# A change to a kernel

A Trainium2 kernel in raw Bass. Each change is traced through the code before it is run; then its result is given, and at the end why.

## The inputs

From the reference program:

~~~python
kernel_name = 'mk_prb_d2_jaxref_r8_09b2d6'
~~~

The reference program's inputs, by name, type and shape:

~~~text
L0_attn_x: float32 [8, 512, 128]
L0_attn_norm_w: float32 [128]
L0_attn_Wq: float32 [128, 128]
L0_attn_Wk: float32 [128, 128]
L0_attn_Wv: float32 [128, 128]
L0_attn_Wqf: float32 [8, 16]
L0_attn_Wkf: float32 [8, 16]
L0_attn_Wout: float32 [256, 128]
L0_ffn_w1_w: float32 [512, 128]
L0_ffn_w1_s: float32 [512]
L0_ffn_w2_w: float32 [512, 128]
L0_ffn_w2_s: float32 [512]
L0_ffn_h1_w: float32 [512, 512]
L0_ffn_h1_s: float32 [512]
L0_ffn_h2_w: float32 [512, 512]
L0_ffn_h2_s: float32 [512]
L0_ffn_w3_w: float32 [128, 512]
L0_ffn_w3_s: float32 [128]
L1_attn_Wq: float32 [128, 128]
L1_attn_bq: float32 [128]
L1_attn_Wk: float32 [128, 128]
L1_attn_bk: float32 [128]
L1_attn_Wv: float32 [128, 128]
L1_attn_bv: float32 [128]
L1_attn_Wo: float32 [128, 128]
L1_attn_bo: float32 [128]
L1_attn_ln_gamma: float32 [128]
L1_attn_ln_beta: float32 [128]
L1_ffn_Wg: float32 [8, 128]
L1_ffn_W1: float32 [8, 128, 512]
L1_ffn_b1: float32 [8, 512]
L1_ffn_W2: float32 [8, 512, 128]
L1_ffn_b2: float32 [8, 128]
~~~

## The kernel

This version passes the check below. Parts that the changes do not touch are left out, as marked.

~~~python
from contextlib import ExitStack
import math
import concourse.bass as bass
from concourse import mybir
F32 = mybir.dt.float32
F32R = mybir.dt.float32r
BF16 = mybir.dt.bfloat16
I32 = mybir.dt.int32
U32 = mybir.dt.uint32
ALU = mybir.AluOpType
ACT = mybir.ActivationFunctionType
AX_X = mybir.AxisListType.X
P = 128
NB, T = 8, 512
FIRST, LAST = 0, NB - 1
NT = T // P
H, D = 16, 8
G, HG = 4, 4
ROWS = 32
FC = 4
E = 8
# ... lines 22 to 27 left out
SCALE = float(D) ** -0.5
TRI_AT = {0: 0, 1: 512, 3: 896, 2: 1024}
TRI_N = {j: T - P * j for j in range(NT)}
PROBS = 1280
SLIDE_AT = {j: WQ * j for j in range(NT)}
SLIDE_N = {j: min(WQ, T - P * j) for j in range(NT)}
SLOTS = 4
LOW = 2 * NT * WQ
SENT, PLACED = 3 * 16, HG * 16
SETUP_LOADS, FIRST_LOADS, LATER_LOADS, EXPERT_LOADS = 5, 10, 21, 2
ROUTING = 6
K2 = 2
ROW = P + 2
STRIDE = NB * T + P
TILES = NB * T // P + E - 1
AFTER = E * STRIDE
# ... lines 44 to 49 stand in the diff
    return [f"{tag}{h}{u}" for h in range(H) for u in "ab"]
GROUP = 10
PAIRS = G * GROUP
LIN_UNITS, CMAX_UNITS, CAUSAL_UNITS = tri_units("lin"), tri_units("cmax"), tri_units("causal")
SMAX_UNITS, SLIDE_UNITS = slide_units("smax"), slide_units("slide")
HALF = PAIRS // 2
AHEAD, LEAD = 12, 8
def maxima(before):
    sliding = [("smax", n) for n in range(len(SMAX_UNITS))]
    return sliding[:AHEAD] + [("cmax", n) for n in range(PAIRS)] + sliding[AHEAD:] if before else sliding
def scores_by(before, d):
    if not before:
        return 8 + (PAIRS - 8) * d // (len(SMAX_UNITS) - 1)
    return LEAD * d // AHEAD if d < AHEAD else LEAD + 61 * (d + 1 - AHEAD) // 60
def third_at(before):
    return 8 if before else 0
def turned_by(d):
    return {AHEAD + HALF + 2: 0, AHEAD + PAIRS + 2: 1}.get(d)
# ... lines 68 to 70 left out
def pairs_order(before):
    units, a = [], 0
    def score(a):
        n = a % PAIRS
        if a < PAIRS:
            return [LIN_UNITS[n]] + ([f"rows{LIN}_{LIN_TURN[n]}"] if n in LIN_TURN else [])
        return ([CAUSAL_UNITS[n]] if before else []) + ([f"rows{LIN}_2"] if n == 5 else []) + ([f"rows{LIN}_3"] if n == 15 else []) +\
            ([f"cols{LIN}"] if n == 21 else []) + ([f"rows{CAUSAL}_{CAUSAL_TURN[n]}"] if before and n in CAUSAL_TURN else []) +\
            (["slide_max"] if n == 31 else [])
    for d, (kind, n) in enumerate(maxima(before)):
        while a < scores_by(before, d):
            units += score(a)
            a += 1
        units += ["third_layer"] if d == third_at(before) else []
        units += [(SMAX_UNITS if kind == "smax" else CMAX_UNITS)[n]]
        units += ["prefix"] if d == 5 and before else []
        units += ["gatesT"] if (kind, n) == ("cmax", 7) else []
        units += [f"causal_max{turned_by(d)}"] if before and turned_by(d) is not None else []
    while a < 2 * PAIRS:
        units += score(a)
        a += 1
    return units
def slide_order(before, this, after):
    units = []
    for n in range(len(SLIDE_UNITS)):
# ... lines 96 to 104 left out
        units += [f"rows{SLIDE}_{SLIDE_TURN[n]}"] if n in SLIDE_TURN and this else []
    return units
def dense_order(this, after):
    units = ["h1_0"] if after else []
    units += [f"rows{SLIDE}_2"] if this else []
    units += ["h1_1", "v1", "h1_2"] if after else []
    units += [f"rows{SLIDE}_3"] if this else []
    units += ["h1_3"] if after else []
    units += [f"cols{SLIDE}"] if this else []
    units += ["h2_0"] if after else []
    units += ["mixed_first"] if this else []
    units += ["h2_1"] if after else []
    units += ["h2_2"] if after else []
    units += ["hT2", "k2", "q2", "xnT2", "v2", "logits"] if this else []
# ... lines 119 to 125 stand in the diff
        return [CAUSAL_UNITS[n]] + ([f"rows{CAUSAL}_{CAUSAL_TURN[n]}"] if n in CAUSAL_TURN else [])
    for n in range(PAIRS):
# ... lines 128 to 136 stand in the diff
TIMES = {"opening": 1, "first": 1, "steady": NB - 2, "last": 1, "tail": 1}
BANKS = 7
def units_of(before, this, after):
    if this:
        return pairs_order(before) + slide_order(before, this, after) + dense_order(this, after)
    return tail_order() if before else slide_order(before, this, after) + dense_order(this, after)
UNITS = {part: units_of(*has) for part, has in PARTS.items()}
def places_of(units):
    at, done, place = 0, [0] * BANKS, {}
    passed = "h1_1" if "h1_1" in units else f"cols{SLIDE}"
    for unit in units:
        at += -len(units) % BANKS if unit == passed else 0
        place[unit] = at % BANKS, done[at % BANKS]
# ... lines 150 to 153 left out
def units_in(part, bank):
    return sum(at == bank for at, _ in PLACE[part].values())
# ... lines 156 to 161 left out
SHAPES = {
    "x": (NB, T, P), "wq": (P, P), "wqT": (P, P), "wk": (P, P), "wv": (P, P), "wqfT": (16, P), "wkfT": (16, P),
# ... lines 164 to 170 left out
    "slot_q": (H, D, T), "slot_k": (H, D, T),
}
def build(nc, dram, out):
    with ExitStack() as ctx:
# ... lines 175 to 197 left out
        Q2, K2b = sb("Q2", [P, G, T], F32R), sb("K2", [P, H, T], F32R)
        V1, V2 = sb("V1", [P, NT, H, D + 1]), sb("V2", [P, NT, H, D + 1])
        probs = sb("probs", [P, SLOTS, 2 * PROBS])
        mx_c, mx_s = sb("mx_c", [P, 2, H * NT // 2]), sb("mx_s", [P, P])
        mrow_c, mrow_s = [sb(f"mrow_c{n}", [H * NT // 2, P], F32R) for n in range(2)], sb("mrow_s", [H * NT, P], F32R)
        ot = sb("ot", [P, 2, T])
        den, rden = sb("den", [P, NT, HG]), sb("rden", [P, NT, HG])
# ... lines 205 to 210 left out
        gatesT = sb("gatesT_s", [P, T])
# ... lines 212 to 219 left out
        with ExitStack() as early:
            Q1, QM, K1 = sb("Q1", [P, G, T], F32R, early), sb("QM", [P, G, T], F32R, early), sb("K1", [P, H, T], F32R, early)
# ... lines 222 to 229 left out
        late = h1T[:, :, :].rearrange("p c t -> p (c t)")
        tile_rows = late[:, 0:XB * ROW].rearrange("p (n c) -> p n c", c=ROW)
        tile_out = late[:, XB * ROW:XB * ROW + OB * P].rearrange("p (n c) -> p n c", c=P)
        tile_xT = late[:, XB * ROW + OB * P:XB * ROW + (OB + 2) * P].rearrange("p (n c) -> p n c", c=P)
        tile_b1 = late[:, XB * ROW + (OB + 2) * P:XB * ROW + (OB + 2) * P + WB * FC].rearrange("p (n c) -> p n c", c=FC)
# ... lines 235 to 240 left out
        heads = pb("heads")
        scratch = {n: nc.dram_tensor(f"slots_of_{n}", (H, ROWS, T), F32, kind="Internal").ap() for n in ("q1", "k1", "qm1", "q2", "k2")}
        sorted_rows = nc.dram_tensor("sorted_rows", (K2 * REGION, ROW), F32, kind="Internal").ap()
        counts = {
            "setup_weights": 0, "first_weights": 0, "masks_ready": 0, "later_weights": 0, "expert_weights": 0, "w3_scaled": 0,
            "cleared": 0, "slots_set": 0, "keys1_cleared": 0, "keys2_cleared": 0, "setup_pe": 0, "setup_dve": 0, "setup_done": 0,
            "x_loaded": 16, "stored": 16, "xa_ready": 1, "y_init": 1,
            "stats1": 1, "stats2": 1, "powered1": 2, "powered2": 2, "xn1": 1, "xn2": 1, "hrow1": 1, "hrow2": 1, "norm1_laps": 2, "norm2_laps": 2,
            "divided0": 2 * G, "divided1": G, "divided2": G, "choice_laps": 13,
            "hi_q1": 1, "hi_k1": 1, "hi_qm1": 1, "hi_q2": 1, "hi_k2": 1,
            "sent_q1": SENT, "sent_k1": SENT, "sent_qm1": SENT, "sent_q2": SENT, "sent_k2": SENT,
            "slots_q1": 16, "slots_k1": PLACED, "slots_qm1": 16, "slots_q2": 16, "slots_k2": PLACED, "placed_c": 2 * PLACED, "placed_s": PLACED,
            "masked0": H // 2, "masked1": H // 2, "masked2": H // 2, "slide_edge": H // 2, "slide_middle": H // 2,
# ... lines 254 to 260 stand in the diff
            counts[f"tile_loaded{n}"] = 0
        for n in range(OB):
            counts[f"tile_added{n}"] = 0
        for n in range(BANKS):
            counts[f"full{n}"] = counts[f"taken{n}"] = 0
        S = {name: ctx.enter_context(nc.semaphore(name)) for name in counts}
        def due(name, sequence, count):
            (b, ahead), each = sequence, counts[name]
            return b * each + (ahead * each + count)
        def in_bank(run, unit):
            part, b = run
            at, n = PLACE[part][unit]
            n += units_before(part, at)
            if part == "steady":
# ... lines 275 to 298 left out
        parts_of = {"q1": (Q2[:, 0, :], Q2[:, 1, :]), "qm1": (Q2[:, 2, :], Q2[:, 3, :]), "k1": (QM[:, 0, :], QM[:, 1, :]),
                    "q2": (Q2[:, 0, :], Q2[:, 1, :]), "k2": (Q2[:, 2, :], Q2[:, 3, :])}
        slots_to = {"q1": Q1, "qm1": QM, "k1": K1, "q2": Q2, "k2": K2b}
        @block.sync
        def _(sp):
            sp.dma_start(x_in[:, :, :], x_v[0]).then_inc(S["x_loaded"], 16)
            setup_loads = [(wqfT, dram["wqfT"]), (wkfT, dram["wkfT"]), (wqT, dram["wqT"]), (blocks, dram["blocks"]), (ident[:, :], dram["ident"])]
            for dst, src in setup_loads:
                sp.dma_start(dst, src).then_inc(S["setup_weights"], 16)
            first_loads = [(wq[:, :], dram["wq"]), (wk[:, :], dram["wk"]), (wv[:, :], dram["wv"]), (norm_w[:, :], dram["norm_w"]),
                           (w1T[:, :], dram["w1T"]), (w2T[:, :], dram["w2T"]), (s1[:, :], dram["s1"]), (s2[:, :], dram["s2"]),
                           (causal_f, dram["causal_neg"]), (slide_f, dram["slide_neg"])]
            for dst, src in first_loads:
                sp.dma_start(dst, src).then_inc(S["first_weights"], 16)
            assert (len(setup_loads), len(first_loads)) == (SETUP_LOADS, FIRST_LOADS)
            for name in scratch:
                sp.dma_start(scratch[name][:, 3 * D:4 * D, :], dram["slot_k" if name in ("k1", "k2") else "slot_q"]).then_inc(S["slots_set"], 16)
            sp.wait_ge(S["slots_set"], 16 * len(scratch))
            def set_keys(name, cleared, parts):
                sp.wait_ge(S[cleared], parts)
                for i in range(HG):
                    row = ROWS * i + 3 * D
                    sp.dma_start(slots_to[name][row:row + D, i:H:HG, :].bitcast(F32), scratch[name].rearrange("(g i) r t -> i r g t", i=HG)[i][3 * D:4 * D])\
                        .then_inc(S["slots_set"], 16)
            def send(name, part, slots):
# ... lines 324 to 337 stand in the diff
                send(name, halves[0], (0, 2) if name in ("k1", "k2") else (0, 1))
                sp.wait_ge(taken_sem(run, name), taken_at(run, name))
                send(name, halves[1], (1,) if name in ("k1", "k2") else (2,))
            def fetch_sent(sequence, name):
                sp.wait_ge(S[f"sent_{name}"], due(f"sent_{name}", sequence, SENT))
                fetch(name)
            def place_max(run, unit, mrow, to, sem):
                sp.wait_ge(taken_sem(run, unit), taken_at(run, unit))
                n = mrow.shape[0] // HG
                for i in range(HG):
                    row = ROWS * i + 3 * D
                    sp.dma_start(to[row:row + 1, :, :].rearrange("p g (n t) -> p (g n) t", t=P).bitcast(F32),
                                 mrow[n * i:n * (i + 1), :].bitcast(F32)).then_inc(S[sem], 16)
            def place_causal(run):
                for n in range(2):
                    place_max(run, f"causal_max{n}", mrow_c[n], Q2[:, G // 2 * n:G // 2 * (n + 1), :], "placed_c")
            def store(run, result_of):
                sp.wait_ge(taken_sem(run, "mixed_causal"), taken_at(run, "mixed_causal"))
                sp.dma_start(out_v[result_of], y[:, :, :]).then_inc(S["stored"], 16)
            def load_x(after_norm_of, which):
                sp.wait_ge(S["xa_ready"], due("xa_ready", after_norm_of, 1))
                sp.wait_ge(S["xn1"], due("xn1", after_norm_of, 1))
                sp.wait_ge(S["hrow1"], due("hrow1", after_norm_of, 1))
                sp.dma_start(x_in[:, :, :], x_v[which]).then_inc(S["x_loaded"], 16)
            def body(run, before, this, after):
# ... lines 363 to 368 left out
                    for name in ("q1", "k1", "qm1"):
                        split_and_send(run, (b, 1), name)
                if this and after:
                    load_x((b, 1), (b + 2) & (NB - 1))
                if before and this:
                    store(run, b - 1)
                if after:
                    if this:
                        sp.wait_ge(taken_sem(run, SLIDE_UNITS[-1]), taken_at(run, SLIDE_UNITS[-1]))
                    fetch_sent((b, 1), "k1")
                    fetch_sent((b, 1), "qm1")
                    fetch_sent((b, 1), "q1")
                if this:
# ... lines 382 to 392 stand in the diff
                sp.dma_start(W2[:, :, :, :].rearrange("p e c n -> p (e c) n"), dram["W2"].rearrange("e (c p) n -> p (e c) n", p=P))\
                    .then_inc(S["expert_weights"], 16)
            def load_tiles():
                sp.wait_ge(S["lists_ready"], 1)
                sp.wait_ge(S["rows_sent"], due("rows_sent", (LAST, 0), NT * K2 * 16))
# ... lines 398 to 403 stand in the diff
                    sp.dma_start(tile_rows[:, i % XB, :], sorted_rows[bass.ds(row, P), :]).then_inc(S[f"tile_loaded{i % XB}"], 16)
            sp.wait_ge(S["setup_done"], 1)
            set_keys("k1", "keys1_cleared", 2)
            load_x((0, 0), 1)
            body(("opening", -1), *PARTS["opening"])
            set_keys("k2", "keys2_cleared", 1)
            body(("first", FIRST), *PARTS["first"])
            for b in range(1, LAST):
                body(("steady", b), *PARTS["steady"])
            body(("last", LAST), *PARTS["last"])
            load_experts()
            tail()
            load_tiles()
            sp.wait_ge(S["stored"], 16 * NB)
            for n in range(OB):
                sp.wait_ge(S[f"tile_added{n}"], 16 * len(range(n, K2 * TILES, OB)))
        @block.tensor
        def _(pe):
# ... lines 422 to 451 left out
            def q_part(buf, h, a, n):
                return buf[:, h // HG, a:a + n]
# ... lines 454 to 459 left out
            def causal_max(run, n):
# ... lines 461 to 468 left out
                scores_into(run, CMAX_UNITS[n], parts)
# ... lines 470 to 484 left out
            def weigh(sequence, kind, g, other=None):
# ... lines 486 to 493 left out
                elif other:
                    pe.wait_ge(S[f"heads_copied{other[0]}"], due(f"heads_copied{other[0]}", other[1], G))
                starts, widths, head = (SLIDE_AT, SLIDE_N, NT * WQ) if kind == SLIDE else (TRI_AT, TRI_N, PROBS)
                for j in range(NT):
                    for i in range(HG):
                        at = head * (i % 2) + starts[j]
                        mm = pe.matmul(heads[ROWS * i:ROWS * i + D + 1, P * j:P * j + widths[j]],
                                       V[:, j, HG * g + i, :], slot_of(kind, 2 * g + i // 2)[:, at:at + widths[j]],
                                       start=(j == 0), stop=(j == NT - 1), skip_group_check=True)
                mm.then_inc(S[f"heads_out{kind}"], 1)
            def turn_heads(run, sequence, kind, g):
                pe.wait_ge(S[f"heads_copied{kind}"], due(f"heads_copied{kind}", sequence, g + 1))
                turn(run, f"rows{kind}_{g}", lambda t: ot[:, g % 2, t * P:(t + 1) * P])
            def turn_attn(run, kind):
                wait_taken(run, f"rows{kind}_{G - 1}")
# ... lines 509 to 512 left out
            def turn_causal_max(run, half):
                turn_max(run, f"causal_max{half}", mx_c[:, half, :], CMAX_UNITS[HALF * (half + 1) - 1])
            def causal(run, sequence, n):
                if n % HALF == 0:
                    pe.wait_ge(S["placed_c"], due("placed_c", sequence, PLACED * (n // HALF + 1)))
                tri_scores(run, CAUSAL_UNITS, K2b, Q2, n)
            def mix_causal(run):
                wait_taken(run, f"cols{CAUSAL}")
                to = to_bank(run, "mixed_causal")
                for t in range(NT):
                    o = to[:, t * P:(t + 1) * P]
                    pe.matmul(o, gatesT[:, t * P:(t + 1) * P], b2[:, :], start=True, stop=False)
# ... lines 525 to 551 left out
            def turn_gates(run, sequence):
                pe.wait_ge(S["gated"], due("gated", sequence, 1))
                turn(run, "gatesT", lambda t: gates[:, t, :], rows=E)
            def pairs_stage(run, before):
                _, b = run
# ... lines 557 to 580 left out
                pe.wait_ge(S["slots_k1"], due("slots_k1", now, PLACED))
                pe.wait_ge(S["slots_qm1"], due("slots_qm1", now, 16))
                a = 0
                for d, (kind, n) in enumerate(maxima(before)):
# ... lines 585 to 593 left out
                    if (kind, n) == ("cmax", 0):
                        pe.wait_ge(S["slots_k2"], due("slots_k2", previous, PLACED))
                        pe.wait_ge(S["slots_q2"], due("slots_q2", previous, 16))
# ... lines 597 to 601 left out
                    if before and turned_by(d) is not None:
                        turn_causal_max(run, turned_by(d))
# ... lines 604 to 606 left out
            def slide_stage(run, before, this, after):
                _, b = run
                now, nxt, previous = (b, 0), (b, 1), (b, -1)
                if this:
                    pe.wait_ge(S["placed_s"], due("placed_s", now, PLACED))
# ... lines 612 to 644 left out
            def dense_stage(run, this, after):
                _, b = run
# ... lines 647 to 678 left out
                if this:
# ... lines 680 to 682 left out
                        dense(run, "h2_2", h2T, hidden_b, 2, range(2, 3))
                    wait_taken(run, "hT2")
                    project(run, "k2", wk1[:, :], hT[:, :])
                    project(run, "q2", wq1[:, :], hT[:, :])
                    if after:
                        dense(run, "h2_2", h2T, hidden_b, 2, range(3, FC))
                    pe.wait_ge(S["xn2"], due("xn2", now, 1))
                    turn(run, "xnT2", lambda t: xn[:, t, :])
                    project_rows(run, "v2", hT, wv1[:, :])
                    wait_taken(run, "xnT2")
                    project_rows(run, "logits", xnT, wgT[:, :], E)
                if after:
                    dense(run, "h2_3", h2T, hidden_b, 3)
# ... lines 696 to 703 stand in the diff
                    if n in CAUSAL_WEIGH:
                        weigh(previous, CAUSAL, CAUSAL_WEIGH[n], (SLIDE, previous))
                    if n in CAUSAL_TURN:
                        turn_heads(run, previous, CAUSAL, CAUSAL_TURN[n])
                for n in range(PAIRS):
# ... lines 709 to 722 stand in the diff
                turn_heads(run, previous, CAUSAL, 3)
                turn_attn(run, CAUSAL)
                mix_causal(run)
            def tile_turn(i):
                pe.wait_ge(S[f"tile_loaded{i % XB}"], 16 * (i // XB + 1))
                pe.transpose(tile_xT_bank(i), tile_rows[:, i % XB, 0:P], ident[:, :]).then_inc(S["tile_turned"], 1)
            def tile_in(i):
                pe.wait_ge(S["tile_staged"], i + 1)
                pe.wait_ge(S["tile_xT_ready"], i + 1)
                if i >= 2:
                    pe.wait_ge(S["tile_gelu"], i - 1)
                for c in range(FC):
                    mm = pe.matmul(tile_hidden_bank(i)[:, c * P:(c + 1) * P], w_in[:, i % WB, c * P:(c + 1) * P], tile_xT[:, i % 2, :], start=True, stop=True)
# ... lines 736 to 764 left out
            pe.wait_ge(S["routing_set"], ROUTING)
            pe.wait_ge(S["slots_set"], 16 * (len(scratch) + 2 * HG))
# ... lines 767 to 769 left out
            for b in range(1, LAST):
# ... lines 771 to 773 left out
            pairs_stage(("last", LAST), True)
            slide_stage(("last", LAST), *PARTS["last"])
            dense_stage(("last", LAST), True, False)
            tail_stage(("tail", NB))
            for unit in UNITS["tail"][-BANKS:]:
                wait_taken(("tail", NB), unit)
            expert_tiles()
        @block.scalar
        def _(act):
# ... lines 783 to 799 left out
            def tri_unit(run, units, slot, n, func, scale, bias):
                half, u = n % 5 // 2, n % 5
                if u == 4:
                    to = slot.rearrange("p (h n) -> p h n", h=2)[:, :, 1024:PROBS]
                else:
                    to = slot[:, PROBS * half + 512 * (u % 2):PROBS * half + 512 * (u % 2 + 1)]
# ... lines 806 to 824 left out
            def causal_stage(run, before):
                _, b = run
# ... lines 827 to 835 left out
            def tail_stage(run):
                previous = (LAST, 0)
# ... lines 838 to 840 left out
            def slide_stage(run, before, this, after):
                _, b = run
# ... lines 843 to 860 left out
            def dense_stage(run, this, after):
                part, b = run
                now = (b, 0)
                if after:
# ... lines 865 to 868 left out
                    if this:
                        act.wait_ge(S["heads_out2"], due("heads_out2", now, G))
                    for c in range(2):
                        gelu(run, f"h2_{c}", hidden_c[c], sh2[:, c:c + 1])
                if this:
                    evacuate(run, "hT2", hT[:, :], ACT.Identity, scale=gamma[:, 0:1], bias=beta[:, 0:1]).then_inc(taken_sem(run, "hT2"), 1)
                    if after:
                        act.wait_ge(S["sent_q1"], due("sent_q1", (b, 1), SENT))
                        act.wait_ge(S["sent_qm1"], due("sent_qm1", (b, 1), SENT))
                    split_hi(run, now, "k2", bk1[:, 0:1])
                    split_hi(run, now, "q2", bq1[:, 0:1])
                    view = scratch["q2"].rearrange("h (s d) t -> s h d t", d=D)
                    high, low = parts_of["q2"]
# ... lines 882 to 886 left out
                    act.wait_ge(taken_sem(run, "q2"), taken_at(run, "q2"))
# ... lines 888 to 900 left out
            def weigh_tile(i):
# ... lines 902 to 904 left out
                act.activation(tile_out[:, i % OB, :], tile_out_bank(i), ACT.Identity, scale=tile_rows[:, i % XB, P:P + 1]).then_inc(S["tile_weighed"], 1)
# ... lines 906 to 925 left out
            for b in range(1, LAST):
# ... lines 927 to 930 left out
            linear_stage(("last", LAST), True)
            causal_stage(("last", LAST), True)
            slide_stage(("last", LAST), *PARTS["last"])
            dense_stage(("last", LAST), True, False)
            tail_stage(("tail", NB))
# ... lines 936 to 941 left out
        def _(pool):
# ... lines 943 to 984 left out
            def send_pad(n):
                pool.indirect_dma_start(out=sorted_rows, out_offset=bass.IndirectOffsetOnAxis(ap=pad_i[:, n:n + 1], axis=0),
                                        in_=pad_row[:, :], in_offset=None).then_inc(S["pads_sent"], 16)
            def add_tile(i):
                if i == 0:
                    pool.wait_ge(S["stored"], 16 * NB)
# ... lines 991 to 994 left out
                pool.indirect_dma_start(out=out.rearrange("b t d -> (b t) d"),
                                        out_offset=bass.IndirectOffsetOnAxis(ap=tile_rows[:, i % XB, P + 1:P + 2].bitcast(U32), axis=0),
                                        in_=tile_out[:, i % OB, :], in_offset=None, bounds_check=NB * T - 1, oob_is_err=False,
                                        compute_op=ALU.add).then_inc(S[f"tile_added{i % OB}"], 16)
            def body(run, before, this, after):
                _, b = run
                now, nxt, previous = (b, 0), (b, 1), (b, -1)
                for p in range(H // 2):
# ... lines 1003 to 1005 left out
                for p in range(H // 2):
# ... lines 1007 to 1010 left out
                for p in range(H // 2):
# ... lines 1012 to 1023 left out
            def set_routing():
                pool.iota(counted[:, 0:NT], [[P, NT]], base=0, channel_multiplier=1).then_inc(S["routing_set"], 1)
                pool.wait_ge(S["routing_set"], 1)
                pool.tensor_copy(token[:, :], counted[:, 0:NT]).then_inc(S["routing_set"], 1)
                pool.wait_ge(S["routing_set"], 2)
# ... lines 1029 to 1031 left out
                last.then_inc(S["routing_set"], 1)
                pool.wait_ge(S["routing_set"], 3)
                pool.tensor_copy(base0[:, :], counted[:, 0:K2 * E])
                pool.tensor_copy(base[:, :], counted[:, 0:K2 * E]).then_inc(S["routing_set"], 1)
                pool.wait_ge(S["routing_set"], 4)
# ... lines 1037 to 1040 left out
                pool.memset(ones[:, :], 1.0).then_inc(S["routing_set"], 1)
                pool.wait_ge(S["routing_set"], 5)
                pool.affine_select(out=before_p[:, :], in_=ones[:, :], compare_op=ALU.is_gt, fill=0.0, base=0,
                                   pattern=[[1, P]], channel_multiplier=-1).then_inc(S["routing_set"], 1)
                for k in range(K2):
                    region = sorted_rows[k * REGION + AFTER:(k + 1) * REGION, :].rearrange("(n p) c -> p n c", p=P)
                    for n in range(E):
                        pool.dma_start(region[:, n, :], pad_row[:, :]).then_inc(S["after_sent"], 16)
            pool.memset(K1[:, H // 2:H, :].bitcast(F32), 0.0).then_inc(S["keys1_cleared"], 1)
            pool.memset(V1[:, :, :, D:D + 1], 1.0)
            pool.memset(V2[:, :, :, D:D + 1], 1.0)
# ... lines 1052 to 1054 left out
            pool.memset(gatesT[:, :], 0.0)
            pool.memset(half_neg[:, :], -0.5).then_inc(S["cleared"], 1)
            pool.wait_ge(S["setup_done"], 1)
            power((0, 0), 1)
            add_input((0, 0))
            pool.memset(K2b[:, :, :].bitcast(F32), 0.0).then_inc(S["keys2_cleared"], 1)
            set_routing()
            pool.wait_ge(S["later_weights"], 16 * LATER_LOADS)
            pool.tensor_tensor(w3T[:, :, :], w3T[:, :, :], s3.unsqueeze(1).to_broadcast([P, FC, P]), ALU.mult).then_inc(S["w3_scaled"], 1)
            pool.wait_ge(S["masks_ready"], 1)
            body(("first", FIRST), *PARTS["first"])
            for b in range(1, LAST):
                body(("steady", b), *PARTS["steady"])
            body(("last", LAST), *PARTS["last"])
# ... lines 1069 to 1078 stand in the diff
        def _(dve):
            def lap(name, sequence, n, ins):
                ins.then_inc(S[name], 1)
                dve.wait_ge(S[name], due(name, sequence, n))
            def stats(sequence, nth, src, eps_inner):
                for t in range(NT):
                    last = dve.bn_stats(bn[:, t, :], src[:, t, :])
                lap(f"norm{nth}_laps", sequence, 1, last)
                for t in range(NT):
                    last = dve.bn_aggr(mv[:, t, :], bn[:, t, :])
                lap(f"norm{nth}_laps", sequence, 2, last)
                dve.tensor_scalar(pw[:, 0, :], mv[:, :, 1], EPS_LN, None, ALU.add)
                dve.tensor_scalar(pw[:, 1, :], mv[:, :, 1], 1.0 + eps_inner, eps_inner * EPS_LN, ALU.mult, ALU.add)\
                    .then_inc(S[f"stats{nth}"], 1)
# ... lines 1093 to 1113 left out
            def v_heads(bank):
                return bank[:, :].rearrange("p (n d) -> p n d", d=D)
# ... lines 1116 to 1122 left out
            def slide_max(run, n):
                h = n // 2
                def part(j, at):
                    to = (h % HG) * G * NT + (h // HG) * NT + j
                    return mx_s[:, to:to + 1], at, slide_neg[:, WIN if j == 0 else 0:WQ]
                row_max(run, SMAX_UNITS[n], [part(2, 0), part(3, WQ)] if n % 2 else [part(0, 0), part(1, WQ)])
            def causal_max(run, n):
                def part(h, j, at):
                    return to_of(h, j), at, causal_neg[:, T - P * (j + 1):T]
                def to_of(h, j):
                    g = h // HG
                    to = (h % HG) * (G // 2) * NT + g % 2 * NT + j
                    return mx_c[:, 2 * g // G, to:to + 1]
# ... lines 1136 to 1141 left out
                row_max(run, CMAX_UNITS[n], parts)
            def negate_max(run, unit, mrow):
                dve.wait_ge(full_sem(run, unit), full_at(run, unit))
                dve.tensor_scalar(mrow[:, :], bank_of(run, unit)[0:mrow.shape[0], 0:P], -1.0, None, ALU.mult).then_inc(taken_sem(run, unit), 1)
# ... lines 1146 to 1148 left out
            def divide_rows(run, sequence, kind, g):
                unit = f"rows{kind}_{g}"
                dve.wait_ge(full_sem(run, unit), full_at(run, unit))
                rows_in = bank_of(run, unit)[:, :].rearrange("p (t i r) -> p t i r", t=NT, r=ROWS)
                if kind == LIN:
                    lap("divided0", sequence, 2 * g + 1, dve.tensor_scalar(den[:, :, :], rows_in[:, :, :, D], EPS_LIN, None, ALU.add))
                    lap("divided0", sequence, 2 * g + 2, dve.reciprocal(rden[:, :, :], den[:, :, :]))
                else:
                    lap(f"divided{kind}", sequence, g + 1, dve.reciprocal(rden[:, :, :], rows_in[:, :, :, D]))
                to = attn[:, :, HG * D * g:HG * D * (g + 1)].rearrange("p t (i d) -> p t i d", d=D)
                dve.tensor_tensor(to, rows_in[:, :, :, 0:D], rden[:, :, :].unsqueeze(3).to_broadcast([P, NT, HG, D]), ALU.mult)\
# ... lines 1160 to 1205 left out
            def count_pads(run):
                dve.wait_ge(taken_sem(run, "prefix"), taken_at(run, "prefix"))
                dve.tensor_scalar(pad_i[:, :], base[:, :], lane[:, 0:1], None, ALU.add).then_inc(S["pads_counted"], 1)
            def list_tiles():
                def lap_list(n, ins):
                    ins.then_inc(S["list_laps"], 1)
                    dve.wait_ge(S["list_laps"], n)
                KE, KT, J = K2 * E, K2 * TILES, TILES - E + 2
                at = 0
                views = []
                for size in (KE, J, KT, KE * J, KE, K2 * E * E, KE, KE, KE, KT * E, KT, KT):
                    views.append(work[:, at:at + size])
                    at += size
                assert at <= WB * T
                n_rows, steps, tile_no, more, tiles, befores, starts, ends, jumps, done, expert, row = views
                def by_k(x):
                    return x.rearrange("p (k e) -> p k e", k=K2)
                dve.tensor_copy(tile_no, counted[:, :])
                lap_list(1, dve.tensor_tensor(n_rows, base[:, :], base0[:, :], ALU.subtract))
                lap_list(2, dve.tensor_scalar(steps, tile_no[:, 0:J], float(P), None, ALU.mult))
                lap_list(3, dve.tensor_tensor(more.rearrange("p (n j) -> p n j", j=J), n_rows.unsqueeze(2).to_broadcast([P, KE, J]),
                                              steps.unsqueeze(1).to_broadcast([P, KE, J]), ALU.is_gt))
                lap_list(4, dve.tensor_reduce(tiles, more.rearrange("p (n j) -> p n j", j=J), AX_X, ALU.add))
                four = befores.rearrange("p (k e j) -> p k e j", k=K2, j=E)
                lap_list(5, dve.tensor_tensor(four, by_k(tiles).unsqueeze(2).to_broadcast([P, K2, E, E]),
                                              earlier[:, :].rearrange("p (e j) -> p e j", j=E).unsqueeze(1).to_broadcast([P, K2, E, E]), ALU.mult))
                lap_list(6, dve.tensor_reduce(by_k(starts), four, AX_X, ALU.add))
                dve.tensor_tensor(ends, starts, tiles, ALU.add)
                lap_list(7, dve.tensor_scalar(jumps, tiles, -float(P), float(STRIDE), ALU.mult, ALU.add))
                past = done.rearrange("p (k i e) -> p k i e", k=K2, e=E)
                lap_list(8, dve.tensor_tensor(past, tile_no[:, 0:TILES].unsqueeze(1).unsqueeze(3).to_broadcast([P, K2, TILES, E]),
                                              by_k(ends).unsqueeze(2).to_broadcast([P, K2, TILES, E]), ALU.is_ge))
                lap_list(9, dve.tensor_reduce(by_k(expert), past, AX_X, ALU.add))
                lap_list(10, dve.tensor_scalar(expert, expert, float(E - 1), None, ALU.min))
                dve.tensor_copy(list_e[:, :], expert)
                lap_list(11, dve.tensor_tensor(past, past, by_k(jumps).unsqueeze(2).to_broadcast([P, K2, TILES, E]), ALU.mult))
                lap_list(12, dve.tensor_reduce(by_k(row), past, AX_X, ALU.add))
                lap_list(13, dve.scalar_tensor_tensor(out=row, in0=tile_no, scalar=float(P), in1=row, op0=ALU.mult, op1=ALU.add))
                lap_list(14, dve.tensor_scalar(row[:, TILES:KT], row[:, TILES:KT], float(REGION - P * TILES), None, ALU.add))
                lap_list(15, dve.tensor_copy(list_r[:, :], row))
                dve.sem_inc(S["lists_ready"], 1)
            def stage_tile(i):
                if i == 0:
                    dve.wait_ge(S["expert_weights"], 16 * EXPERT_LOADS)
                if i >= WB:
                    dve.wait_ge(S["tile_out_full"], i - WB + 1)
                e = dve.value_load(list_e[0:1, i:i + 1], min_val=0, max_val=E - 1)
                dve.tensor_copy(w_in[:, i % WB, :].unsqueeze(1), W1[:, bass.ds(e, 1), :])
                dve.tensor_copy(tile_b1[:, i % WB, :].unsqueeze(1), b1[:, :].rearrange("p (e c) -> p e c", c=FC)[:, bass.ds(e, 1), :])
                dve.tensor_copy(w_out[:, i % WB, :].unsqueeze(1), W2[:, :, :, :].rearrange("p e c n -> p e (c n)")[:, bass.ds(e, 1), :])\
                    .then_inc(S["tile_staged"], 1)
# ... lines 1257 to 1269 left out
            def take_gates(run):
                take(run, "gatesT", gatesT[0:E, :], lambda x: x[0:E, :])
            def pairs_stage(run, before, after):
                _, b = run
# ... lines 1274 to 1276 left out
                def beside_scores(a):
# ... lines 1278 to 1288 left out
                    if a == PAIRS + 31:
                        negate_max(run, "slide_max", mrow_s)
# ... lines 1291 to 1293 left out
                for d, (kind, n) in enumerate(maxima(before)):
# ... lines 1295 to 1308 left out
                    if before and turned_by(d) is not None:
                        negate_max(run, f"causal_max{turned_by(d)}", mrow_c[turned_by(d)])
# ... lines 1311 to 1313 left out
            def slide_stage(run, before, this, after):
                _, b = run
# ... lines 1316 to 1345 left out
                if this:
                    mask_middle(run, H // 2 - 1)
            def dense_stage(run, this, after):
                _, b = run
# ... lines 1350 to 1353 left out
                if after:
                    take(run, "v1", V1[:, :, :, 0:D].rearrange("p t h d -> p (t h) d"), v_heads)
                if this:
# ... lines 1357 to 1363 left out
                    stats(now, 2, x1, EPS_LN)
                    normalize(now, 2, x1)
                    split_lo(run, now, "k2", bk1[:, 0:1])
                    split_lo(run, now, "q2", bq1[:, 0:1])
                    take(run, "xnT2", xnT[:, :])
                    dve.wait_ge(full_sem(run, "v2"), full_at(run, "v2"))
                    dve.tensor_tensor(V2[:, :, :, 0:D], bank_of(run, "v2")[:, :].rearrange("p (t h d) -> p t h d", t=NT, d=D),
                                      bv1[:, :].rearrange("p (h d) -> p h d", d=D).unsqueeze(1).to_broadcast([P, NT, H, D]), ALU.add)\
                        .then_inc(taken_sem(run, "v2"), 1)
                    take(run, "logits", lg[:, :, :], lambda x: x[:, 0:NT * E].rearrange("p (t e) -> p t e", e=E))
                    shift_logits(run, now)
                    choose_experts(now)
            def tail_stage(run):
                previous = (LAST, 0)
# ... lines 1378 to 1383 stand in the diff
                        copy_heads(previous, CAUSAL, n // 10 - 1)
                    if n in CAUSAL_TURN:
                        divide_rows(run, previous, CAUSAL, CAUSAL_TURN[n])
                for n in range(PAIRS):
                    while a < tail_scores_by(n):
                        beside_scores(a)
                        a += 1
# ... lines 1391 to 1404 stand in the diff
                add_mixed(run, previous)
            dve.memset(heads[:, :], 0.0)
            dve.memset(mx_c[:, :], 0.0)
            dve.memset(mx_s[:, :], 0.0)
            dve.memset(K1[:, 0:H // 2, :].bitcast(F32), 0.0).then_inc(S["keys1_cleared"], 1)
            dve.wait_ge(S["setup_weights"], 16 * SETUP_LOADS)
            dve.wait_ge(S["setup_pe"], 1)
            dve.tensor_tensor(bdm, bank[0][:, 0:P], blocks, ALU.mult).then_inc(S["setup_dve"], 1)
            dve.wait_ge(S["cleared"], 1)
            dve.wait_ge(S["setup_pe"], 2)
            dve.tensor_copy(wqm[:, :], bank[0][:, P:2 * P]).then_inc(S["setup_done"], 1)
            first_stats((0, 0))
            normalize((0, 0), 1, x_in)
# ... lines 1418 to 1420 left out
            dve.tensor_copy(slide_neg[:, :], slide_f).then_inc(S["masks_ready"], 1)
            slide_stage(("opening", -1), False, False, True)
            dense_stage(("opening", -1), False, True)
            dve.wait_ge(S["later_weights"], 16 * LATER_LOADS)
            pairs_stage(("first", FIRST), False, True)
            slide_stage(("first", FIRST), *PARTS["first"])
            dense_stage(("first", FIRST), True, True)
            for b in range(1, LAST):
                pairs_stage(("steady", b), True, True)
                slide_stage(("steady", b), *PARTS["steady"])
                dense_stage(("steady", b), True, True)
            pairs_stage(("last", LAST), True, False)
            slide_stage(("last", LAST), *PARTS["last"])
# ... lines 1434 to 1440 stand in the diff
                take_xT(i)
def lay_out(i):
    import numpy as np
    def c(a):
        return np.ascontiguousarray(np.asarray(a, np.float32))
    def chunks(a):
        return c(np.reshape(a, (-1, P)).T)
    q, k = np.arange(P)[:, None], np.arange(P)[None, :]
    w = np.arange(WQ)[None, :]
    e = np.arange(E)
    ones = np.zeros((H, D, T), np.float32)
    ones[:, 0] = 1.0
    return {
        "x": c(i["L0_attn_x"]), "wq": c(i["L0_attn_Wq"]), "wqT": c(np.transpose(i["L0_attn_Wq"])), "wk": c(i["L0_attn_Wk"]),
        "wv": c(i["L0_attn_Wv"]), "wqfT": c(np.tile(np.transpose(i["L0_attn_Wqf"]), (1, H))),
        "wkfT": c(np.tile(np.transpose(i["L0_attn_Wkf"]), (1, H))), "wout": c(np.reshape(i["L0_attn_Wout"], (2, P, P))),
# ... lines 1457 to 1468 left out
        "blocks": (q // D == k // D).astype(np.float32), "slot_q": np.zeros((H, D, T), np.float32), "slot_k": ones,
    }
def kernel(**inputs):
# ... lines 1472 to 1476 left out
    out = nc.dram_tensor("out", (NB, T, P), F32, kind="ExternalOutput").ap()
# ... lines 1478 to 1480 left out
~~~

## The check

Each version is built for the chip and then run in the instruction-level simulator with its race detector on. The run must end, and the outputs must be finite and agree with the reference within bounds. A version can fail by a data race, a semaphore race, a deadlock, NaN or inf, wrong values, a read of memory that it has not written, or a refusal by the build. The simulator fills memory that was never written with NaN and refuses most reads of bytes that still belong to an earlier tile. The race detector takes semaphore waits and drains, with what follows from them, as order. Queue order serves between TensorE's matmuls and transposes, except in the row-tile case below; on another engine it does not order a compute instruction's write after an earlier compute instruction's read, whatever the distance. It also counts as data races, when nothing orders them, two engines on one PSUM bank and 32-partition quadrant, reads included; two matmuls from different row tiles of one tiling mode into one bank and quadrant; and two Pool instructions in which different Q7 cores both read or both write the same 16 partitions, the cores being counted from each operand's start partition. A wait on an engine's compute instruction covers its earlier compute instructions. Most reads of SBUF or PSUM bytes last written under another tensor's name are refused, padding included.

## Change 1, to the kernel above

~~~diff
--- before.py
+++ after.py
@@ -44,6 +44,7 @@
 REGION = AFTER + P * E
 NOWHERE = 1 << 16
 XB, OB, WB = 8, 4, 4
+PADS_BESIDE = 6
 def tri_units(tag):
     return [f"{tag}{u}" for p in range(H // 2) for u in (f"{2 * p}a", f"{2 * p}b", f"{2 * p + 1}a", f"{2 * p + 1}b", f"_{p}")]
 def slide_units(tag):
@@ -119,7 +120,7 @@
     units += ["h2_3"] if after else []
     return units
 def tail_scores_by(n):
-    return max(0, n - HALF - 9)
+    return max(0, n - HALF - 7)
 def tail_order():
     units, a = ["prefix"], 0
     def score(n):
@@ -128,9 +129,10 @@
         while a < tail_scores_by(n):
             units += score(a)
             a += 1
-        units += [CMAX_UNITS[n]] + (["gatesT"] if n == 7 else []) + (["causal_max0"] if n == HALF + 2 else [])
+        units += [CMAX_UNITS[n]] + (["gatesT"] if n == 7 else []) + (["causal_max0"] if n == HALF else [])
+    units += ["causal_max1"]
     for a in range(a, PAIRS):
-        units += (["causal_max1"] if a == 12 else []) + score(a)
+        units += score(a)
     return units + [f"rows{CAUSAL}_2", f"rows{CAUSAL}_3", f"cols{CAUSAL}", "mixed_causal"]
 PARTS = {"opening": (False, False, True), "first": (False, True, True), "steady": (True, True, True), "last": (True, True, False),
          "tail": (True, False, False)}
@@ -254,7 +256,7 @@
             "heads_out0": G, "heads_out1": G, "heads_out2": G, "heads_copied0": G, "heads_copied1": G, "heads_copied2": G,
             "x1_ready": 1, "shifted": 1, "exped": 1, "gated": 1, "picked": 1, "placed": 1, "rows_filled": 2, "gates_filled": 1,
             "token_laps": 1, "hidden_ready": 1, "third_added": 1, "rows_sent": NT * K2 * 16,
-            "routing_set": 0, "after_sent": 0, "pads_sent": 0, "pads_counted": 0, "list_laps": 0, "lists_ready": 0,
+            "late_k2": 0, "late_q2": 0, "routing_set": 0, "after_sent": 0, "pads_sent": 0, "pads_counted": 0, "list_laps": 0, "lists_ready": 0,
             "tile_staged": 0, "tile_turned": 0, "tile_xT_ready": 0, "tile_hidden_full": 0, "tile_gelu": 0, "tile_out_full": 0, "tile_weighed": 0,
         }
         for n in range(XB):
@@ -324,14 +326,15 @@
                 view = scratch[name].rearrange("h (s d) t -> s h d t", d=D)
                 for s in slots:
                     sp.dma_start(view[s], part.bitcast(F32)).then_inc(S[f"sent_{name}"], 16)
-            def fetch(name):
+            def fetch(name, groups=slice(0, G), sem="slots"):
                 to = slots_to[name]
                 if name in ("k1", "k2"):
-                    groups = scratch[name].rearrange("(g i) r t -> i r g t", i=HG)
+                    by_row = scratch[name].rearrange("(g i) r t -> i r g t", i=HG)
                     for i in range(HG):
-                        sp.dma_start(to[ROWS * i:ROWS * i + 3 * D, i:H:HG, :].bitcast(F32), groups[i][0:3 * D]).then_inc(S[f"slots_{name}"], 16)
+                        sp.dma_start(to[ROWS * i:ROWS * i + 3 * D, HG * groups.start + i:HG * groups.stop:HG, :].bitcast(F32), by_row[i][0:3 * D, groups])\
+                            .then_inc(S[f"{sem}_{name}"], 16)
                 else:
-                    sp.dma_start(to[:, :, :].bitcast(F32), scratch[name].rearrange("(g i) r t -> (i r) g t", i=HG)).then_inc(S[f"slots_{name}"], 16)
+                    sp.dma_start(to[:, groups, :].bitcast(F32), scratch[name].rearrange("(g i) r t -> (i r) g t", i=HG)[:, groups]).then_inc(S[f"{sem}_{name}"], 16)
             def split_and_send(run, sequence, name):
                 halves = parts_of[name]
                 sp.wait_ge(S[f"hi_{name}"], due(f"hi_{name}", sequence, 1))
@@ -382,11 +385,17 @@
                     split_and_send(run, (b, 0), "k2")
                     if before:
                         sp.wait_ge(S["heads_out1"], due("heads_out1", (b, -1), G))
-                    fetch_sent((b, 0), "k2")
-                    fetch_sent((b, 0), "q2")
+                    if after:
+                        fetch_sent((b, 0), "k2")
+                        fetch_sent((b, 0), "q2")
+                    else:
+                        for name in ("k2", "q2"):
+                            sp.wait_ge(S[f"sent_{name}"], due(f"sent_{name}", (b, 0), SENT))
+                        for half, sem in ((slice(0, G // 2), "slots"), (slice(G // 2, G), "late")):
+                            fetch("k2", half, sem)
+                            fetch("q2", half, sem)
             def tail():
                 place_causal(("tail", NB))
-                store(("tail", NB), LAST)
             def load_experts():
                 sp.wait_ge(S["heads_out2"], due("heads_out2", (LAST, 0), G))
                 sp.dma_start(W1[:, :, :], dram["W1"].rearrange("e p n -> p e n")).then_inc(S["expert_weights"], 16)
@@ -398,6 +407,8 @@
                 sp.wait_ge(S["pads_sent"], 16 * K2 * E)
                 sp.wait_ge(S["after_sent"], 16 * K2 * E)
                 for i in range(K2 * TILES):
+                    if i == XB:
+                        store(("tail", NB), LAST)
                     if i >= XB:
                         sp.wait_ge(S[f"tile_added{(i - XB) % OB}"], 16 * ((i - XB) // OB + 1))
                     row = sp.value_load(list_r[0:1, i:i + 1], min_val=0, max_val=K2 * REGION - P)
@@ -696,8 +707,6 @@
             def tail_stage(run):
                 previous = (LAST, 0)
                 prefix(run, previous)
-                pe.wait_ge(S["slots_k2"], due("slots_k2", previous, PLACED))
-                pe.wait_ge(S["slots_q2"], due("slots_q2", previous, 16))
                 a = 0
                 def scores(n):
                     causal(run, previous, n)
@@ -709,14 +718,19 @@
                     while a < tail_scores_by(n):
                         scores(a)
                         a += 1
+                    if n == 0:
+                        pe.wait_ge(S["slots_k2"], due("slots_k2", previous, PLACED))
+                        pe.wait_ge(S["slots_q2"], due("slots_q2", previous, 16))
+                    if n == HALF:
+                        pe.wait_ge(S["late_k2"], PLACED)
+                        pe.wait_ge(S["late_q2"], 16)
                     causal_max(run, n)
                     if n == 7:
                         turn_gates(run, previous)
-                    if n == HALF + 2:
+                    if n == HALF:
                         turn_causal_max(run, 0)
+                turn_causal_max(run, 1)
                 for a in range(a, PAIRS):
-                    if a == 12:
-                        turn_causal_max(run, 1)
                     scores(a)
                 turn_heads(run, previous, CAUSAL, 2)
                 weigh(previous, CAUSAL, 3)
@@ -1069,10 +1083,12 @@
             for n in range(NT * K2):
                 send_row((LAST, 0), n)
             pool.wait_ge(S["pads_counted"], 1)
+            for n in range(K2 * E - PADS_BESIDE):
+                send_pad(n)
             for p in range(H // 2):
                 mask_tri(("tail", NB), (LAST, 0), CAUSAL, CAUSAL_UNITS, p)
-                for n in range(K2):
-                    send_pad(K2 * p + n)
+                if p < PADS_BESIDE:
+                    send_pad(K2 * E - PADS_BESIDE + p)
             for i in range(K2 * TILES):
                 add_tile(i)
         @block.vector
@@ -1378,6 +1394,7 @@
                 weigh_experts(previous)
                 place_rows(run, previous)
                 count_pads(run)
+                list_tiles()
                 a = 0
                 def beside_scores(n):
                     if n in (18, 28, 38):
@@ -1391,14 +1408,14 @@
                     causal_max(run, n)
                     if n == 7:
                         take_gates(run)
-                    if n == HALF + 2:
+                    if n == HALF:
                         negate_max(run, "causal_max0", mrow_c[0])
+                negate_max(run, "causal_max1", mrow_c[1])
                 for a in range(a, PAIRS):
-                    if a == 12:
-                        negate_max(run, "causal_max1", mrow_c[1])
-                        list_tiles()
                     beside_scores(a)
                 divide_rows(run, previous, CAUSAL, 2)
+                for i in range(2):
+                    stage_tile(i)
                 copy_heads(previous, CAUSAL, 3)
                 divide_rows(run, previous, CAUSAL, 3)
                 take(run, f"cols{CAUSAL}", attnT[:, CAUSAL, :])
@@ -1434,7 +1451,6 @@
             dense_stage(("last", LAST), True, False)
             tail_stage(("tail", NB))
             for i in range(2):
-                stage_tile(i)
                 take_xT(i)
             for i in range(2, K2 * TILES):
                 stage_tile(i)
~~~

### Trace

1. The hunks, in order.
- PADS_BESIDE = 6 is a new constant.
- `tail_scores_by` goes from n-29 to n-27, with HALF = 20.
- `tail_order` moves causal_max0 from after CMAX 22 to after CMAX 20, and causal_max1 from before score 12 to after the CMAX loop.
- `counts` gains late_k2 and late_q2.
- `fetch` takes a group slice and a semaphore prefix.
- In the last block, SP fetches k2/q2 in two halves.
- The final store moves from `tail()` into `load_tiles` at i == XB.
- PE moves its slots_k2/slots_q2 waits to n == 0, adds late waits at n == HALF, and moves both turns.
- Pool sends ten pads ahead of the masks and six beside them.
- DVE runs `list_tiles` after `count_pads`, moves both negations, and stages tiles 0 and 1 inside the tail.

2. Does `fetch` with slices cover the same bytes? For k2, half 0, i = 1, the destination heads are `HG * 0 + 1 : 8 : 4` = 1, 5. The source is `by_row[1][0:24, 0:2]`, groups 0 and 1, which are heads 1 and 5. Both sides are [24, 2, 512]. For half 1, i = 3, the heads are 11:16:4 = 11, 15, from groups 2 and 3. The default slice gives i:16:4 as before. For q2 the sides are `to[:, 0:2, :]` and `[:, 0:2]` of the (i r) g t view, both [128, 2, 512]. The destination's partitions stay in dim 0.

3. Do the counts agree? In the last block slots_k2 gains 4·16 = 64 = PLACED and slots_q2 gains 16, as in each earlier block, so the cumulative `due(..., previous, ...)` for block 7 is 8·64 and 8·16. late_k2 gets 64 and late_q2 gets 16, once each, and PE waits for exactly those full values. Every half has its own semaphore, so an engine increment from the second half cannot fill the first half's count. The Trainium skill's DMA page warns of that when two DMAs in flight share a count; here each wait is for the sum of everything issued.

4. Q2 also holds the parts being sent: k2 from Q2 groups 2 and 3, q2 from groups 0 and 1. Could a half fetch overwrite a part still being read? The loop `sp.wait_ge(S[f"sent_{name}"], ...)` covers both names before either half is issued. Both sends have landed by then. Reads by the preceding block's causal scores are covered by the heads_out1 wait of (b, -1), unchanged.

5. Does any PE read of K2/Q2 precede its wait? In the tail loop at n = 0, `tail_scores_by(0)` = 0, so no score is issued; the slots waits come next, then causal_max(0). Each head pair has five CMAX units, so n = 0..19 are pairs 0..3, heads 0..7, groups 0 and 1. At n = 20 the late waits stand before causal_max(20), which starts at heads 8 and 9. The first score is at n = 28, a = 0. Scores 20 and up touch heads 8+, long after. Every read of the second half is behind its own wait.

6. `place_max` writes row 24 of each slot of Q2, bytes that the q2 fetch also writes. Two orders are needed. For groups 0–1: the fetch, then PE's slots_q2 wait, CMAX 0..19, the turn, DVE's negation, then SP's `taken_sem` wait. PE reads of groups 0–1 by the maxima end at n = 19, and the transpose follows n = 20 on PE; its completion covers them. Maxima n = 21..39 read groups 2–3 only while the half-0 placement runs. For groups 2–3: late_q2, then CMAX 39, the turn of half 1, the negation and the placement. Write after write and write after read are both ordered.

7. Turn order. `turn_causal_max(run, 0)` needs CMAX_UNITS[19] taken; `turn_causal_max(run, 1)` needs CMAX_UNITS[39]. PE at n = 20 issues CMAX 20 and then the turn; the list has CMAX_20 followed by causal_max0; DVE does causal_max(20) and then negates. After the loop all three have causal_max1 next. Bank places therefore match issue order. DVE writing `mx_c[:, 1]` at n = 20 while PE reads `mx_c[:, 0]` concerns different bytes.

8. Does the new interleaving deadlock? At n = 39 the bound is 12, so scores 0..11 are issued before CMAX 39. Those need placed_c for half 0 only (n // 20 = 0). SP reaches `place_causal` after `load_experts`, whose wait on heads_out2 belongs to the slide and dense stages of the last block. Score 20 needs 2·PLACED, and causal_max1 is turned before score 12. DVE's copy_heads in `beside_scores` are at 18, 28 and 38, outside the loop's 0..11. The CAUSAL_WEIGH and CAUSAL_TURN tables are left out; PE, DVE and `tail_order` all issue scores by the same bound, so their relative order agrees.

9. Pads: 10 first (n = 0..9), then p = 0..5 gives 10..15. Each index is sent once; pads_sent reaches 256 = 16·K2·E, the amount SP waits for. pads_counted is waited on before the first. Pad rows start past each region's count, and STRIDE has P rows beyond NB·T, so no new overlap arises. The six late ones follow masks, which do not need SP's store.

10. `list_tiles` early: its inputs base, base0, counted and earlier. `count_pads` has just waited for `taken_sem(run, "prefix")` and itself reads base; nothing printed writes base later. Intermediate results are lapped, and `lists_ready` follows lap 15. The wait at lap 11 covers the copy into list_e.

11. Which bytes does `work` occupy? The definition is left out; the assert against WB * T suggests w_in, and 1627 words are used. The early tensors Q1, QM and K1 could lie below it. Their last readers are linear and slide matmuls of the last block; DVE has taken later PE results (logits, and the prefix behind them) before the tail's list. PE waits for slots_k1, slots_qm1 and placed_s put DMA writers behind that too. The old position also ran beside live causal scores, so overlap with K2, Q2 or probs would have conflicted already.

12. Staging tiles 0 and 1 before `copy_heads(..., 3)`. `stage_tile(0)` waits expert_weights 32, issued by SP before `tail()`, so it cannot depend on DVE's tail. w_in slot 0 is overwritten after lap 15, so the list's reads are finished. tile_b1 lies in h1T, whose dense use belongs to blocks with `after`; the last has none. w_out's placement is unseen. PE still waits `tile_staged` i + 1, and tiles 2 on start at the old place.

13. The store at i == 8. Tiles 0..7 load without needing tile_added; then SP waits mixed_causal taken and stores, before the tile_added0 wait. mixed_causal comes from `add_mixed`, which does not need SP's tile loads or this store. Tile loads now can run beside the tail, into h1T, after lists_ready, rows_sent, pads_sent and after_sent; y is not that memory. Adds to out still wait for all eight stores.

14. Two more semaphores leave the total near 112.

15. No fault is found on the printed lines. The riskiest new accesses are the half fetch of Q2/K2, closed by `pe.wait_ge(S["late_q2"], 16)` with its k2 companion, and the early write of w_out, whose address is unseen. The remaining doubt is a race from that left-out layout. The forecast is a pass.

Verdict before the run: it passes the check (chance of passing: 80 in 100).

### Result

The version passed the check. It also gave the right result on a Trainium2 chip.

## Why change 1 passed

A near version failed with a semaphore race:

~~~text
SemaphoreRace: PE (I-9405) waits for semaphore $145 slots_k2 >= 512, which can be met by SP (I-538) (incremented it to 464), SP (I-539) (incremented it to 480), SP (I-540) (incremented it to 496), SP (I-541) (incremented it to 512) and also by SP (I-543) (incremented it to 528), SP (I-544) (incremented it to 544), SP (I-545) (incremented it to 560), SP (I-546) (incremented it to 576): on hardware the wait may pass after either.
~~~

From that version to this one:

~~~diff
--- before.py
+++ after.py
@@ -257,5 +257,5 @@
             "x1_ready": 1, "shifted": 1, "exped": 1, "gated": 1, "picked": 1, "placed": 1, "rows_filled": 2, "gates_filled": 1,
             "token_laps": 1, "hidden_ready": 1, "third_added": 1, "rows_sent": NT * K2 * 16,
-            "routing_set": 0, "after_sent": 0, "pads_sent": 0, "pads_counted": 0, "list_laps": 0, "lists_ready": 0,
+            "late_k2": 0, "late_q2": 0, "routing_set": 0, "after_sent": 0, "pads_sent": 0, "pads_counted": 0, "list_laps": 0, "lists_ready": 0,
             "tile_staged": 0, "tile_turned": 0, "tile_xT_ready": 0, "tile_hidden_full": 0, "tile_gelu": 0, "tile_out_full": 0, "tile_weighed": 0,
         }
@@ -327,5 +327,5 @@
                 for s in slots:
                     sp.dma_start(view[s], part.bitcast(F32)).then_inc(S[f"sent_{name}"], 16)
-            def fetch(name, groups=slice(0, G)):
+            def fetch(name, groups=slice(0, G), sem="slots"):
                 to = slots_to[name]
                 if name in ("k1", "k2"):
@@ -333,7 +333,7 @@
                     for i in range(HG):
                         sp.dma_start(to[ROWS * i:ROWS * i + 3 * D, HG * groups.start + i:HG * groups.stop:HG, :].bitcast(F32), by_row[i][0:3 * D, groups])\
-                            .then_inc(S[f"slots_{name}"], 16)
+                            .then_inc(S[f"{sem}_{name}"], 16)
                 else:
-                    sp.dma_start(to[:, groups, :].bitcast(F32), scratch[name].rearrange("(g i) r t -> (i r) g t", i=HG)[:, groups]).then_inc(S[f"slots_{name}"], 16)
+                    sp.dma_start(to[:, groups, :].bitcast(F32), scratch[name].rearrange("(g i) r t -> (i r) g t", i=HG)[:, groups]).then_inc(S[f"{sem}_{name}"], 16)
             def split_and_send(run, sequence, name):
                 halves = parts_of[name]
@@ -392,7 +392,7 @@
                         for name in ("k2", "q2"):
                             sp.wait_ge(S[f"sent_{name}"], due(f"sent_{name}", (b, 0), SENT))
-                        for half in (slice(0, G // 2), slice(G // 2, G)):
-                            fetch("k2", half)
-                            fetch("q2", half)
+                        for half, sem in ((slice(0, G // 2), "slots"), (slice(G // 2, G), "late")):
+                            fetch("k2", half, sem)
+                            fetch("q2", half, sem)
             def tail():
                 place_causal(("tail", NB))
@@ -719,7 +719,10 @@
                         scores(a)
                         a += 1
-                    if n % HALF == 0:
-                        pe.wait_ge(S["slots_k2"], due("slots_k2", previous, PLACED * (1 + n // HALF)))
-                        pe.wait_ge(S["slots_q2"], due("slots_q2", previous, 16 * (1 + n // HALF)))
+                    if n == 0:
+                        pe.wait_ge(S["slots_k2"], due("slots_k2", previous, PLACED))
+                        pe.wait_ge(S["slots_q2"], due("slots_q2", previous, 16))
+                    if n == HALF:
+                        pe.wait_ge(S["late_k2"], PLACED)
+                        pe.wait_ge(S["late_q2"], 16)
                     causal_max(run, n)
                     if n == 7:
~~~

The easiest place to break is splitting the last block's K2/Q2 fetch in two while PE starts on the first half. The order is SP `fetch("k2", half, sem)`, `fetch("q2", half, sem)`, then both again for the other half, with no wait between.

In the near version both halves incremented `slots_k2`. Seven earlier blocks leave 7·64 = 448; the first half's four DMAs (I-538 to I-541) take it to 512, the second half's (I-543 to I-546) to 576. PE's wait for 512 at n = 0 can therefore be met with second-half increments standing in for a first-half one, so CMAX 0 could read heads not yet landed. The message points to the rule: a wait must not be reachable by increments that it did not count, unless they are ordered after the wait or after the increments that it counted; here the second half's are ordered after neither. The DMA skill page gives the hardware reason: each DMA's engines finish independently, so when DMAs in flight share a semaphore, a wait for less than the sum of their increments can pass before the first has landed.

Here `sem` is "slots" or "late". `slots_k2 >= 512` needs every first-half increment, and nothing later adds to it; `late_k2 >= PLACED` before CMAX 20 needs all 64. The q2 pair works alike: 128 and 16. Earlier blocks fetch once per name, with PE's wait between successive fetches. The near version on a chip: not run.

The trace in hindsight. The forecast was right. Step 3 decided it: "Every half has its own semaphore, so an engine increment from the second half cannot fill the first half's count", which is the near version's failure. Step 5 added that no read of the second half precedes `late_k2`/`late_q2`. The recounts hold: 512 and 128, first score at n = 28, scores 0..11 by n = 39, 256 for the pads, 1627 words in `list_tiles`, 112 semaphores.

Step 11 (where `work` lies), step 12 (`w_out`) and step 13 (`y`, `add_mixed`) rested on left-out lines. The checker's pass settles those doubts for the simulator's detector; the chip run shows one right result, not the absence of a race.

To carry over. When one DMA fetch is split so that a consumer may start on the first part, check that the parts in flight increment different semaphores, or that the wait needs every increment issued so far. A cumulative threshold on a shared semaphore does not tell which of the parts in flight together landed.
